# Expert feed-forward, final block: row buffers, per-row semaphores and turn length decoupled from the output buffers

A Trainium2 kernel in raw Bass, reviewed for correctness before it was run.

## The reference

~~~python
import numpy as np
import jax
import jax.numpy as jnp
def _softmax(x, axis=-1):
    return jax.nn.softmax(x, axis=axis)
def _gelu(x):
    return jax.nn.gelu(x, approximate=True)
def _silu(x):
    return jax.nn.silu(x)
def _sigmoid(x):
    return jax.nn.sigmoid(x)
def _layernorm(x, axis=-1, eps=1e-05):
    m = jnp.mean(x, axis=axis, keepdims=True)
    v = jnp.var(x, axis=axis, keepdims=True)
    return (x - m) / jnp.sqrt(v + eps)
def _scatter_add(tgt, idx, src, axis=0):
    return tgt.at[idx].add(src)
def _segment_sum(src, seg, n):
    return jax.ops.segment_sum(src, seg, n)
kernel_name = 'mk_decoder_preln_d1_seqx_r4_8d1f09'
def setup_inputs(seed: int=0):
    np.random.seed(seed)
    _w = jnp.asarray
    def _rec_inputs():
        import jax
        import jax.numpy as jnp
        _rk = jax.random.key(seed)
        x = -0.0003929 + 0.9999 * jax.random.normal(jax.random.fold_in(_rk, 1), (32, 112, 512), jnp.float32)
        _lenS = 112 - jax.random.randint(jax.random.fold_in(_rk, 7), (32,), 0, max(1, 112 // 4) + 1, jnp.int32)
        _lenS2 = 375 - jax.random.randint(jax.random.fold_in(_rk, 8), (32,), 0, max(1, 375 // 4) + 1, jnp.int32)
        _ctx_1024P = jax.random.normal(jax.random.fold_in(_rk, 11), (32, 16, 256), jnp.float32)
        _ctx_1024c = jax.random.dirichlet(jax.random.fold_in(_rk, 511), 0.3 * jnp.ones((16,), jnp.float32), (32, 375))
        _ctx_1024t = jnp.einsum('bsk,bkd->bsd', _ctx_1024c, _ctx_1024P)
        _ctx_1024t = _ctx_1024t * jax.lax.rsqrt(jnp.mean(jnp.square(_ctx_1024t)) + 1e-12) * 0.953939
        ctx_1024 = -0.000494167 + 1.00018 * (_ctx_1024t + 0.3 * jax.random.normal(jax.random.fold_in(_rk, 611), (32, 375, 256), jnp.float32))
        _validS = jnp.arange(112)[None, :] < _lenS[:, None]
        _validS2 = jnp.arange(375)[None, :] < _lenS2[:, None]
        _causal = jnp.tril(jnp.ones((112, 112), dtype=bool))
        mask_BxS2_bf1 = jnp.ones((32, 375), dtype=bool)
        return (x, ctx_1024, mask_BxS2_bf1)
    x, ctx_1024, mask_BxS2_bf1 = _rec_inputs()
    def _L0_attn_setup():
        import jax, jax.numpy as jnp
        import numpy as np
        EMBED_DIM = 512
        NUM_HEADS = 16
        HEAD_DIM = EMBED_DIM // NUM_HEADS
        NUM_KV_GROUPS = 2
        WINDOW = 64
        KV_DIM = NUM_KV_GROUPS * HEAD_DIM
        key = jax.random.key(seed)
        ks = jax.random.split(key, 9)
        B, L, C = (2, 1024, EMBED_DIM)
        s = 1.0 / np.sqrt(C)
        return {'x': jax.random.normal(ks[0], (B, L, C), dtype=jnp.float32), 'Wq': jax.random.normal(ks[1], (C, C), dtype=jnp.float32) * s, 'bq': jnp.zeros((C,), dtype=jnp.float32), 'Wk': jax.random.normal(ks[2], (C, KV_DIM), dtype=jnp.float32) * s, 'bk': jnp.zeros((KV_DIM,), dtype=jnp.float32), 'Wv': jax.random.normal(ks[3], (C, KV_DIM), dtype=jnp.float32) * s, 'bv': jnp.zeros((KV_DIM,), dtype=jnp.float32), 'Wo': jax.random.normal(ks[4], (C, C), dtype=jnp.float32) * s, 'bo': jnp.zeros((C,), dtype=jnp.float32)}
    _L0_attn_all = _L0_attn_setup()
    _L0_attn_in = {k: v for k, v in _L0_attn_all.items() if k in ('Wq', 'bq', 'Wk', 'bk', 'Wv', 'bv', 'Wo', 'bo')}
    del _L0_attn_all
    def _L0_xattn_setup():
        import jax, jax.numpy as jnp
        import numpy as np
        N_HEADS = 16
        N_KV_HEADS = 8
        HEAD_DIM = 128
        D_TEXT = 512
        D_VISION = 256
        GROUPS = N_HEADS // N_KV_HEADS
        key = jax.random.key(seed)
        ks = jax.random.split(key, 6)
        B, T_text, T_vis = (4, 512, 144)
        text_hidden = jax.random.normal(ks[0], (B, T_text, D_TEXT), dtype=jnp.float32)
        vision_tokens = jax.random.normal(ks[1], (B, T_vis, D_VISION), dtype=jnp.float32)
        vision_mask = jnp.ones((B, T_vis), dtype=bool)
        s = 0.02
        Wq = jax.random.normal(ks[2], (D_TEXT, N_HEADS * HEAD_DIM), dtype=jnp.float32) * s
        Wk = jax.random.normal(ks[3], (D_VISION, N_KV_HEADS * HEAD_DIM), dtype=jnp.float32) * s
        Wv = jax.random.normal(ks[4], (D_VISION, N_KV_HEADS * HEAD_DIM), dtype=jnp.float32) * s
        Wo = jax.random.normal(ks[5], (N_HEADS * HEAD_DIM, D_TEXT), dtype=jnp.float32) * s
        return {'text_hidden': text_hidden, 'vision_tokens': vision_tokens, 'vision_mask': vision_mask, 'Wq': Wq, 'Wk': Wk, 'Wv': Wv, 'Wo': Wo}
    _L0_xattn_all = _L0_xattn_setup()
    _L0_xattn_in = {k: v for k, v in _L0_xattn_all.items() if k in ('Wq', 'Wk', 'Wv', 'Wo')}
    del _L0_xattn_all
    def _L0_ffn_setup():
        import jax, jax.numpy as jnp
        import numpy as np
        B, S, H, E = (4, 512, 512, 8)
        key = jax.random.key(seed)
        k_x, k_wg, k_w, k_b = jax.random.split(key, 4)
        x = jax.random.normal(k_x, (B, S, H), dtype=jnp.float32)
        wg = jax.random.normal(k_wg, (H, E), dtype=jnp.float32) * (1.0 / np.sqrt(H))
        W = jax.random.normal(k_w, (E, H, H), dtype=jnp.float32) * (1.0 / np.sqrt(H))
        b = jax.random.normal(k_b, (E, H), dtype=jnp.float32) * 0.01
        return {'x': x, 'wg': wg, 'W': W, 'b': b}
    _L0_ffn_all = _L0_ffn_setup()
    _L0_ffn_in = {k: v for k, v in _L0_ffn_all.items() if k in ('wg', 'W', 'b')}
    del _L0_ffn_all
    return {'x': x, 'ctx_1024': ctx_1024, 'mask_BxS2_bf1': mask_BxS2_bf1, 'L0_attn_Wq': _L0_attn_in['Wq'], 'L0_attn_bq': _L0_attn_in['bq'], 'L0_attn_Wk': _L0_attn_in['Wk'], 'L0_attn_bk': _L0_attn_in['bk'], 'L0_attn_Wv': _L0_attn_in['Wv'], 'L0_attn_bv': _L0_attn_in['bv'], 'L0_attn_Wo': _L0_attn_in['Wo'], 'L0_attn_bo': _L0_attn_in['bo'], 'L0_xattn_Wq': _L0_xattn_in['Wq'], 'L0_xattn_Wk': _L0_xattn_in['Wk'], 'L0_xattn_Wv': _L0_xattn_in['Wv'], 'L0_xattn_Wo': _L0_xattn_in['Wo'], 'L0_ffn_wg': _L0_ffn_in['wg'], 'L0_ffn_W': _L0_ffn_in['W'], 'L0_ffn_b': _L0_ffn_in['b']}
def reference(x, ctx_1024, mask_BxS2_bf1, L0_attn_Wq, L0_attn_bq, L0_attn_Wk, L0_attn_bk, L0_attn_Wv, L0_attn_bv, L0_attn_Wo, L0_attn_bo, L0_xattn_Wq, L0_xattn_Wk, L0_xattn_Wv, L0_xattn_Wo, L0_ffn_wg, L0_ffn_W, L0_ffn_b):
    import jax
    import jax.numpy as jnp
    def _L0_attn_ref(x, Wq, bq, Wk, bk, Wv, bv, Wo, bo):
        import jax, jax.numpy as jnp
        import numpy as np
        EMBED_DIM = 512
        NUM_HEADS = 16
        HEAD_DIM = EMBED_DIM // NUM_HEADS
        NUM_KV_GROUPS = 2
        WINDOW = 64
        KV_DIM = NUM_KV_GROUPS * HEAD_DIM
        B, L, C = x.shape
        W = WINDOW
        H, G, D = (NUM_HEADS, NUM_KV_GROUPS, HEAD_DIM)
        R = H // G
        pad_l = (W - L % W) % W
        xp = jnp.pad(x, ((0, 0), (0, pad_l), (0, 0)))
        Lp = xp.shape[1]
        q = (xp @ Wq + bq).reshape(B, Lp, H, D).transpose(0, 2, 1, 3)
        k = (xp @ Wk + bk).reshape(B, Lp, G, D).transpose(0, 2, 1, 3)
        v = (xp @ Wv + bv).reshape(B, Lp, G, D).transpose(0, 2, 1, 3)
        num_windows = (Lp - W) // (W // 2) + 1
        starts = jnp.arange(num_windows) * (W // 2)
        idx = starts[:, None] + jnp.arange(W)
        qw = q[:, :, idx, :]
        kw = k[:, :, idx, :]
        vw = v[:, :, idx, :]
        qg = qw.reshape(B, R, G, num_windows, W, D)
        scale = 1.0 / np.sqrt(D)
        scores = jnp.einsum('brgnqd,bgnkd->brgnqk', qg, kw) * scale
        attn = jax.nn.softmax(scores, axis=-1)
        og = jnp.einsum('brgnqk,bgnkd->brgnqd', attn, vw)
        o = og.reshape(B, H, num_windows, W, D)
        o = o.transpose(0, 2, 3, 1, 4).reshape(B, num_windows * W, H * D)
        o = o[:, :L, :]
        return o @ Wo + bo
    def _L0_xattn_ref(text_hidden, vision_tokens, vision_mask, Wq, Wk, Wv, Wo):
        import jax, jax.numpy as jnp
        import numpy as np
        N_HEADS = 16
        N_KV_HEADS = 8
        HEAD_DIM = 128
        D_TEXT = 512
        D_VISION = 256
        GROUPS = N_HEADS // N_KV_HEADS
        B, T_text, _ = text_hidden.shape
        T_vis = vision_tokens.shape[1]
        scale = jnp.float32(np.sqrt(HEAD_DIM))
        q = (text_hidden @ Wq).reshape(B, T_text, N_HEADS, HEAD_DIM).transpose(0, 2, 1, 3)
        k = (vision_tokens @ Wk).reshape(B, T_vis, N_KV_HEADS, HEAD_DIM).transpose(0, 2, 1, 3)
        v = (vision_tokens @ Wv).reshape(B, T_vis, N_KV_HEADS, HEAD_DIM).transpose(0, 2, 1, 3)
        k = jnp.repeat(k, GROUPS, axis=1)
        v = jnp.repeat(v, GROUPS, axis=1)
        scores = jnp.einsum('bhtd,bhsd->bhts', q, k) / scale
        mask = vision_mask[:, None, None, :]
        scores = jnp.where(mask, scores, -jnp.inf)
        attn = jax.nn.softmax(scores, axis=-1)
        attn = jnp.nan_to_num(attn, nan=0.0)
        out = jnp.einsum('bhts,bhsd->bhtd', attn, v)
        out = out.transpose(0, 2, 1, 3).reshape(B, T_text, N_HEADS * HEAD_DIM)
        return out @ Wo
    def _L0_ffn_ref(x, wg, W, b):
        import jax, jax.numpy as jnp
        import numpy as np
        B, S, H, E = (4, 512, 512, 8)
        Bv, Sv, Hv = x.shape
        Ev = W.shape[0]
        xt = x.reshape(-1, Hv)
        logits = xt @ wg
        probs = jax.nn.softmax(logits, axis=-1)
        idx = jnp.argmax(probs, axis=-1)
        gate = jnp.take_along_axis(probs, idx[:, None], axis=1)
        onehot = jax.nn.one_hot(idx, Ev, dtype=x.dtype)
        expert_out = jnp.einsum('nh,eoh->neo', xt, W) + b[None, :, :]
        combine = onehot * gate
        out = jnp.einsum('ne,neo->no', combine, expert_out)
        return out.reshape(Bv, Sv, Hv)
    x = x + _L0_attn_ref(_layernorm(x, axis=-1), L0_attn_Wq, L0_attn_bq, L0_attn_Wk, L0_attn_bk, L0_attn_Wv, L0_attn_bv, L0_attn_Wo, L0_attn_bo)
    x = x + _L0_xattn_ref(_layernorm(x, axis=-1), ctx_1024, mask_BxS2_bf1, L0_xattn_Wq, L0_xattn_Wk, L0_xattn_Wv, L0_xattn_Wo)
    x = x + _L0_ffn_ref(_layernorm(x, axis=-1), L0_ffn_wg, L0_ffn_W, L0_ffn_b)
    return x
_drawn_inputs = setup_inputs
def setup_inputs(seed=0):
    import zlib
    import numpy as np
    out = dict(_drawn_inputs(seed))
    spreads = {'L0_attn_bq': (0.0, 0.1),
     'L0_attn_bk': (0.0, 0.8),
     'L0_attn_bv': (0.0, 0.1),
     'L0_attn_bo': (0.0, 0.1)}
    factors = {'L0_xattn_Wq': 2.68, 'L0_ffn_b': 8.0}
    for name, (base, spread) in spreads.items():
        noise = np.random.default_rng([zlib.crc32(name.encode()), seed]).standard_normal(out[name].shape)
        drawn = base * np.exp(spread * noise) if base else spread * noise
        out[name] = jnp.asarray(drawn.astype(out[name].dtype))
    for name, factor in factors.items():
        out[name] = (out[name] * factor).astype(out[name].dtype)
    return out
~~~

## The kernel before

This version passed the check below.

Parts that the change does not touch are left out, as marked.

~~~python
from contextlib import ExitStack, contextmanager
import numpy as np
import concourse.bass as bass
from concourse import mybir
F32 = mybir.dt.float32
F32R = mybir.dt.float32r
I32 = mybir.dt.int32
U32 = mybir.dt.uint32
ALU = mybir.AluOpType
ACT = mybir.ActivationFunctionType
AX = mybir.AxisListType
P = 128
HI, LO = 0, 1
PASSES = ((HI, HI), (HI, LO), (LO, HI))
NEG = 1.0e30
class Turn:
    def __init__(self, at, reg=None):
        self.at, self.reg = at, reg
    def count(self, per, more):
        if self.reg is None:
            return self.at * per + more
        return self.reg * per + (self.at * per + more)
# ... lines 23 to 30 left out
def semaphores(nc, phase):
    used = []
    def sem(name):
        used.append(nc.alloc_semaphore(name=f"{phase}_{name}"))
# ... lines 35 to 76 left out
def window_attention(nc, B, T, x, Wq, bq, Wk, bk, Wv, bv, Wo, bo, x1, h2T, slots, rest):
    C = x.shape[2]
    KC = C // P
    WIN, D = 64, 32
    HEADS = C // D
    R0, R1 = WIN, T - WIN
    QT, KT = WIN // 2 + R1, WIN // 2 + WIN
    TB = 4
    TURNS = B // TB
    SCALE = float(1.0 / np.sqrt(D))
    EPS = 1e-5
    KQ = [("K", 0)] + [("Q", m) for m in range(KC)]
    HEAD = [[("N", s) for s in range(TB)] + KQ]
    FULL = [
# ... lines 91 to 95 left out
    FIRST = [[f for f in fs if not (f[0] == "A" and s < 1 or f[0] == "O" and s < 2 or f[0] == "M" and s < 3)]
             for s, fs in enumerate(FULL)]
    LAST = [[f for f in fs if f[0] not in "NKQ"] for fs in FULL]
    TAIL = [[("O", 0), ("A", 0), ("M", 0)], [("O", 1), ("M", 1)], [("M", 2)]]
    fills = Fills(HEAD, FIRST, FULL, LAST, TAIL, TURNS, 4)
    AHEAD = [[0, 1], [2], [3], []]
    HALVED = "KQVWANM"
    def back(turn, s, n):
        return (turn, s - n) if s >= n else (turn.before(), s - n + TB)
    with ExitStack() as stack:
        def sb(name, shape, dt=F32):
            return stack.enter_context(nc.sbuf_tensor(f"w_{name}", shape, dt))
# ... lines 108 to 135 left out
        R = slots.shape[1]
# ... lines 137 to 140 left out
        def bank(name):
            return stack.enter_context(nc.psum_tensor(f"w_{name}", [P, 512], F32))
# ... lines 143 to 169 left out
        N_KV = 2
# ... lines 171 to 173 left out
        with nc.Block() as block:
            loop = TURNS - 2
            @block.sync
            def _(sp):
# ... lines 178 to 180 left out
                def load_xa(turn, s, free):
                    n = row(turn, s)
                    if free is not None:
                        sp.wait_ge(h1_ready, free)
                        sp.nop(nofuse=True)
                    sp.dma_start(xa[:, s, :], x[bass.ds(n, 1)].rearrange("a t c -> (a t) c")).then_inc(xa_in[s], 16)
                def load_xr(turn, s):
                    n = row(turn, s)
                    if not (turn.reg is None and turn.at == 0):
# ... lines 190 to 192 left out
                        sp.nop(nofuse=True)
                    sp.dma_start(xr[:, s, :], x[bass.ds(n, 1)].rearrange("a t c -> (a t) c")).then_inc(xr_in[s], 16)
                for s in range(TB):
                    load_xa(Turn(0), s, None)
# ... lines 197 to 212 left out
                def store_x1(turn, s, at, f):
# ... lines 214 to 216 left out
                    sp.nop(nofuse=True)
                    sp.dma_start(x1[bass.ds(n, 1)].rearrange("a t c -> (a t) c"), xr[:, s, :]).then_inc(x1_out[s], 16)
                def store_h2(turn, s, at, f):
                    t = turn.count(TB * T, (s - 1) * T)
# ... lines 221 to 223 left out
                    for a in (HI, LO):
                        sp.dma_start(h2T[a, :, :, bass.ds(t, 2 * T)].rearrange("c p t -> p c t"),
                                      hs[:, s // 2, a].bitcast(F32)).then_inc(h2_out[s // 2], 16)
                def stores(turn, s, fs):
# ... lines 228 to 233 left out
                SLOTS = slots_t.shape[1]
                assert 4 * TURNS <= SLOTS < 4 * TURNS + 4
                def clear_slots(turn):
                    n = turn.count(4, 0)
                    n = sp.snap(n) if turn.reg is not None else n
                    sp.dma_start(slots_t[:, bass.ds(n, 4), :], blank[:]).then_inc(blank_out, 16)
                def turn_of(turn, last=False):
                    for s, fs in enumerate(fills.lists[fills.which(turn)]):
# ... lines 242 to 253 left out
                for s, fs in enumerate(TAIL):
                    stores(Turn(TURNS), s, fs)
                sp.dma_start(slots_t[:, 4 * TURNS:SLOTS, :], blank[:, 0:SLOTS - 4 * TURNS, :]).then_inc(blank_out, 16)
                sp.dma_start(rest.rearrange("(n p) c -> p n c", p=P), blank[:, :, 0:C]).then_inc(blank_out, 16)
                sp.wait_ge(blank_out, 16 * (TURNS + 2))
# ... lines 259 to 262 left out
            B_ALL = 16 * (KC + 5)
# ... lines 264 to 549 left out
            def _(pe):
# ... lines 551 to 555 left out
                def fill(turn, f):
                    kind, n = f
                    k = fills.free(turn, f)
                    if not (isinstance(k, int) and k == 0):
                        pe.wait_ge(fill_done, k)
                        if turn.reg is not None and (kind in "KOW" or (kind, n) == ("A", 0)):
                            pe.nop(nofuse=True)
                    out = ps_f[fills.bank(turn, f)]
# ... lines 564 to 586 left out
                    elif kind == "A":
                        at, s = back(turn, n, 1)
                        pe.wait_ge(pT_lo, at.count(8, 2 * s + 2))
                        if s == 0:
                            pe.wait_ge(fill_done, fills.until(at, ("W", 1)))
                        rows = out[:, 0:KC * T].rearrange("p (c t) -> p c t", c=KC)
                        for w, (lo, hi) in enumerate(((0, R0), (R0, T))):
                            last = product(rows[:, :, lo:hi],
                                           [(vd[:, a, s, w, q, :],
                                             pT[:, b_].rearrange("p (c q) t -> p q c t", q=2)[:, q, :, lo:hi])
# ... lines 597 to 648 left out
def cross_attention(nc, half, B, T, S, h2T, ctx, mask, Wq, Wk, Wv, Wo, base, result):
    D = 128
    C = h2T.shape[1] * P
    KC = C // P
    CD = ctx.shape[2]
    CC = CD // P
    G = 4
    H = 2 * G
    SE = S + S % 2
    CHUNKS = [(k, min(P, SE - k)) for k in range(0, SE, P)]
    NKC = len(CHUNKS)
    WIDE = NKC * P
    assert 0 < SE - S or S % 2 == 0
    T2 = 2 * T
    TURNS = B // 2
    SCALE = float(1.0 / np.sqrt(D))
    mdt = mask.dtype
    LATE = [("Q", 0, 3), ("K", 0, 3), ("V", 0, 1), ("V", 0, 2)]
    FULL = [
# ... lines 668 to 676 left out
    HEAD = [f for f in [("C", 0, 0), ("C", 0, 1)] + [("K", 0, g) for g in range(G)] + [("V", 0, c) for c in range(NKC)] +
            [("C", 1, 0), ("C", 1, 1)] + [("Q", 0, g) for g in range(G)] if f not in LATE]
    FIRST = [[f for f in fs if f[0] != "O"] for fs in FULL]
    LAST = [[f for f in fs if f[0] == "O" or f in LATE or (f[0] in "KV" and f[1] == 1)] for fs in FULL]
    TAIL = [("O", 0, 0), ("O", 0, 1)]
    NF = sum(map(len, FULL))
    NF0 = sum(map(len, FIRST))
    BASE = len(HEAD) + NF0 - NF
# ... lines 685 to 701 left out
    def made(turn, fill):
        return fills_until(turn if fill[1] == 1 or fill in LATE else turn.before(), fill)
    def fills_of(turn):
        steps = LAST if turn.at == TURNS - 1 else FIRST if turn.at == 0 and turn.reg is None else FULL
# ... lines 706 to 718 left out
    with ExitStack() as stack:
        def sb(name, shape, dt=F32):
            return stack.enter_context(nc.sbuf_tensor(f"x{half}_{name}", shape, dt))
# ... lines 722 to 744 left out
        def bank(name):
            return stack.enter_context(nc.psum_tensor(f"x{half}_{name}", [P, 512], F32))
# ... lines 747 to 764 left out
        WIDTH = 512
# ... lines 766 to 772 left out
        W_KV, W_Q, W_ALL = 2 * CC, 2 * CC + KC * H * D // WIDTH, len(stages)
# ... lines 774 to 778 left out
        SLOTS = len(slots)
# ... lines 780 to 785 left out
        with nc.Block() as block:
            turns_in_loop = TURNS - 2
            @block.sync
            def _(sp):
                def load_ctx(turn, odd, waits):
# ... lines 791 to 795 left out
                    sp.dma_start(ctxn[:, odd, 0:S // P, :],
                                 ctx[bass.ds(b, 1), 0:whole, :].rearrange("a (c p) d -> p (a c) d", p=P)) \
                        .then_inc(ctx_in[odd], 16)
                    sp.dma_start(ctxn[0:S - whole, odd, NKC - 1, :],
                                 ctx[bass.ds(b, 1), whole:S, :].rearrange("a p d -> (a p) d")) \
                        .then_inc(ctx_in[odd], 16)
                    sp.dma_start(mraw[:, odd], mask[bass.ds(b, 1), :].to_broadcast([T, S])).then_inc(mask_in[odd], 16)
                def load_x(turn, waits):
                    t = sp.snap(turn.count(T2, 0)) if turn.reg is not None else turn.count(T2, 0)
# ... lines 805 to 807 left out
                    for a in (HI, LO):
                        sp.dma_start(x2[:, a].bitcast(F32), h2T[a, :, :, bass.ds(t, T2)].rearrange("c p t -> p c t")) \
                            .then_inc(x_in, 16)
                def row(turn, n):
                    b = turn.count(2, n)
                    return bass.ds(sp.snap(b) if turn.reg is not None else b, 1)
                def load_base(turn):
                    for n in range(2):
                        b = row(turn, n)
                        if turn.reg is not None or turn.at > 0:
                            sp.wait_ge(stored[n], turn.count(16, 0))
                            sp.nop(nofuse=True)
# ... lines 820 to 826 left out
                for n, (src, _) in enumerate(stages):
                    if n >= SLOTS:
                        sp.wait_ge(w_lo, n - SLOTS + 1)
                    sp.dma_start(slots[n % SLOTS], src).then_inc(w_in[n % SLOTS], 16)
                    if n == 2 * CC - 1:
                        sp.wait_ge(padded, 1)
# ... lines 833 to 881 left out
            def source(f, b):
# ... lines 883 to 885 left out
                if kind == "V":
                    rows = CHUNKS[n][1]
                    return b[0:rows, 0:G * D], [v[0:rows, odd, a, n, :] for a in (HI, LO)]
                if kind == "Q":
                    return (b[:, 0:2 * T2].rearrange("p (h t) -> p h t", h=2),
# ... lines 891 to 893 left out
            def _(act):
                def split(n):
                    act.wait_ge(w_in[n % SLOTS], 16 * (n // SLOTS + 1))
                    act.activation(stages[n][1][:, HI], slots[n % SLOTS], ACT.Copy).then_inc(w_hi, 1)
                def fill(turn, f, before, b):
                    act.wait_ge(fill_ready, before + 1)
# ... lines 900 to 946 left out
            def _(dve):
# ... lines 948 to 952 left out
                def split(n):
                    dst = stages[n][1]
                    dve.wait_ge(w_hi, n + 1)
                    dve.tensor_tensor(dst[:, LO], slots[n % SLOTS], dst[:, HI].bitcast(F32), ALU.subtract) \
                        .then_inc(w_lo, 1)
                def fill(turn, f, before, b):
# ... lines 959 to 1041 left out
            def _(pe):
# ... lines 1043 to 1048 left out
                def fill(turn, f, before, b, fed):
# ... lines 1050 to 1055 left out
                    if kind == "C":
                        for c, (k, rows) in enumerate(CHUNKS):
                            last = pe.transpose(out[:, k:k + rows], ctxn[0:rows, odd, c, n * P:(n + 1) * P],
                                                ident[0:rows, 0:rows])
                        last.then_inc(fill_ready, 1)
                        return
# ... lines 1062 to 1064 left out
                    elif kind == "V":
                        k, rows = CHUNKS[n]
                        groups = [[(out[0:rows, 0:G * D], ctxT[:, odd, a, c, k:k + rows], wv[:, b_, c, :])
                                   for c in range(CC) for a, b_ in PASSES]]
                    elif kind == "Q":
# ... lines 1070 to 1113 left out
                def pv(turn, s):
# ... lines 1115 to 1118 left out
                    if not (turn.reg is None and turn.at == 0 and s == 0):
                        pe.wait_ge(o_lo, turn.count(8, s))
                    jobs = [(v[0:rows, odd, a, c, g * D:(g + 1) * D], pT[0:rows, s % 2, b_, c, :])
                            for c, (_, rows) in enumerate(CHUNKS) for a, b_ in PASSES]
                    for m, (w, x) in enumerate(jobs):
                        last = pe.matmul(ps_o[:, 0:T2], w, x, start=m == 0, stop=m == len(jobs) - 1)
# ... lines 1125 to 1157 left out
def expert_ffn(nc, B, T, x2, wg, W, b, slots, out):
    C = x2.shape[2]
    R = slots.shape[1]
    MEAN, RSTD, GATE, TOKEN = range(C, C + 4)
    KC = C // P
    E = W.shape[0]
    TILES = B * T // P
    SLOTS = TILES + E - 1
    EPS = 1e-5
    BF16 = mybir.dt.bfloat16
    with ExitStack() as stack:
        def sb(name, shape, dt=F32, to=stack):
            return to.enter_context(nc.sbuf_tensor(f"m_{name}", shape, dt))
        sem = stack.enter_context(semaphores(nc, "m"))
        wT = sb("wT", [P, 2, KC, E, C], F32R)
        owner = sb("owner", [P, SLOTS], I32)
        ident = sb("ident", [P, P])
        with ExitStack() as inner:
            def ib(name, shape, dt=F32):
                return sb(name, shape, dt, inner)
            def bank(name):
                return inner.enter_context(nc.psum_tensor(f"m_{name}", [P, 512], F32))
            tokens = ib("tokens", [P, TILES, R])
            hn = ib("hn", [P, 4, C])
            hT = ib("hT", [P, 2, KC, P])
            wgs = ib("wgs", [P, KC, E])
            logits = ib("logits", [P, TILES, E])
            order = ib("order", [P, TILES, E])
            before = ib("before", [P, TILES, E])
            best = ib("best", [P, TILES])
            total = ib("total", [P, TILES])
            chosen = ib("chosen", [P, TILES, E], BF16)
            slotf = ib("slotf", [P, TILES])
            slot = ib("slot", [P, TILES], U32)
            number = ib("number", [P, 2, 1, E])
            start = ib("start", [P, E])
            ownerf = ib("ownerf", [P, SLOTS])
            lower = ib("lower", [P, P], BF16)
            ones = ib("ones", [P, P], BF16)
            room = hT[:].rearrange("p a c t -> p (a c t)")
            N1, N2 = TILES * E, SLOTS * E
            like, places = (room[:, k * N1:(k + 1) * N1].rearrange("p (t e) -> p t e", e=E) for k in range(2))
            ends, steps = (room[:, 2 * N1 + k * N2:2 * N1 + (k + 1) * N2].rearrange("p (t e) -> p t e", e=E)
                           for k in range(2))
            assert 2 * (N1 + N2) <= 2 * C
            power = ib("power", [P, 1])
            st = ib("st", [P, 4, 6])
            mv = ib("mv", [P, 4, 2])
            rs = ib("rs", [P, 4, 1])
            ps = [bank(f"a{n}") for n in range(4)]
            ps_l = [bank(f"l{n}") for n in range(2)]
# ... lines 1209 to 1218 left out
            TURNS = TILES // 4
# ... lines 1220 to 1222 left out
            with nc.Block() as block:
                @block.sync
                def _(sp):
                    x2_t = x2.rearrange("b t c -> (b t) c").rearrange("(n p) c -> p n c", p=P)
                    def load_x(turn, half):
                        n = turn.count(4, 2 * half)
                        n = sp.snap(n) if turn.reg is not None else n
                        if turn.at > 0:
                            sp.wait_ge(x_in[half], turn.count(16, 0))
                            sp.nop(nofuse=True)
                        sp.dma_start(tokens[:, bass.ds(n, 2), 0:C], x2_t[:, bass.ds(n, 2), :]).then_inc(x_in[half], 16)
                    def load_w(turn, o):
                        n = turn.count(1, 0)
                        n = sp.snap(n) if turn.reg is not None else n
                        if turn.at > 0:
                            sp.wait_ge(w_ready, turn.count(KC, o - KC + 1))
                            sp.nop(nofuse=True)
                        sp.dma_start(hn[:, o, :], W[bass.ds(n, 1), o * P:(o + 1) * P, :].rearrange("a p h -> (a p) h")) \
                            .then_inc(w_in[o], 16)
                    for half in range(2):
# ... lines 1243 to 1254 left out
                def _(pool):
# ... lines 1256 to 1282 left out
                    pool.wait_ge(logit_ps, 2 * TURNS)
                    pool.iota(steps.rearrange("p t e -> p (t e)"), pattern=[[1, SLOTS], [0, E]], base=0,
                              channel_multiplier=0, allow_small_or_imprecise_dtypes=True).then_inc(tri_done, 1)
                    pool.wait_ge(tri_done, 4)
                    pool.wait_ge(slots_ready, 1)
                    for t in range(TILES):
                        pool.indirect_dma_start(out=slots, out_offset=bass.IndirectOffsetOnAxis(ap=slot[:, t:t + 1], axis=0),
                                                in_=tokens[:, t, :], in_offset=None).then_inc(scattered, 16)
                    pool.wait_ge(scattered, 16 * TILES)
                @block.scalar
                def _(act):
# ... lines 1294 to 1301 left out
                    def fill_w(turn, o):
                        act.wait_ge(w_ready, turn.count(KC, o + 1))
                        dst = wT[:, HI, :, bass.ds(turn.count(1, 0), 1), o * P:(o + 1) * P]
                        act.activation(dst.rearrange("p c a o -> p (c a) o"), ps[o][:].rearrange("p (c t) -> p c t", c=KC),
                                       ACT.Copy).then_inc(w_hi, 1)
# ... lines 1307 to 1317 left out
                def _(dve):
# ... lines 1319 to 1324 left out
                    def stats(turn, half):
# ... lines 1326 to 1329 left out
                        for k in range(2):
                            src = tokens[:, bass.ds(turn.count(4, 2 * half + k), 1), 0:C].rearrange("p a c -> p (a c)")
                            dve.bn_stats(st[:, 2 * half + k, :], src).then_inc(st_ready, 1)
                        for k in range(2):
# ... lines 1334 to 1336 left out
                    def normal(turn, half):
# ... lines 1338 to 1341 left out
                        for src, col in ((mv[:, two, 0:1], MEAN), (rs[:, two, :], RSTD)):
                            last = dve.tensor_copy(tokens[:, bass.ds(n, 2), col:col + 1], src)
                        last.then_inc(kept, 1)
                        if not (turn.reg is None and turn.at == 0):
                            dve.wait_ge(hT_ps, turn.count(2, half - 1))
                            dve.nop(nofuse=True)
                        for k in range(2 * half, 2 * half + 2):
                            src = tokens[:, bass.ds(turn.count(4, k), 1), 0:C].rearrange("p a c -> p (a c)")
                            last = dve.tensor_scalar(hn[:, k, :], src, mv[:, k, 0:1], rs[:, k, :],
                                                     ALU.subtract, ALU.mult)
                        last.then_inc(hn_ready, 1)
                    def keep_logits(turn, half):
                        dve.wait_ge(logit_ps, turn.count(2, half + 1))
                        dve.tensor_copy(logits[:, bass.ds(turn.count(4, 2 * half), 2), :],
                                        ps_l[half][:, 0:2 * E].rearrange("p (k e) -> p k e", k=2)).then_inc(logit_ready, 1)
                    def turn_of(turn):
# ... lines 1358 to 1363 left out
                    def fill_w(turn, o):
                        dve.wait_ge(w_hi, turn.count(KC, o + 1))
                        hi, lo = (wT[:, a, :, bass.ds(turn.count(1, 0), 1), o * P:(o + 1) * P]
                                  .rearrange("p c a o -> p (c a) o") for a in (HI, LO))
                        dve.tensor_tensor(lo, ps[o][:].rearrange("p (c t) -> p c t", c=KC), hi.bitcast(F32),
# ... lines 1369 to 1399 left out
                    link(dve.tensor_reduce(total[:], places, AX.X, ALU.add))
                    dve.reciprocal(tokens[:, :, GATE:GATE + 1].rearrange("p t a -> p (t a)"), total[:])
                    dve.wait_ge(ranked, 1)
                    inside, each = (ps_r[k][:, 0:TILES * E].rearrange("p (t e) -> p t e", e=E) for k in range(2))
# ... lines 1404 to 1419 left out
                    dve.tensor_copy(slot[:], slotf[:]).then_inc(slots_ready, 1)
                    link(dve.tensor_tensor(ends, steps, over_t(past, SLOTS), ALU.is_ge))
                    link(dve.tensor_reduce(ownerf[:], ends, AX.X, ALU.add))
                    link(dve.tensor_scalar(ownerf[:], ownerf[:], float(E - 1), None, ALU.min))
                    link(dve.tensor_copy(owner[:], ownerf[:]))
                    with dve.Fori(0, E) as j:
                        for o in range(KC):
                            fill_w(Turn(0, j), o)
                @block.tensor
                def _(pe):
                    pe.wait_ge(const_done, 2)
                    def rows(turn, half):
                        pe.wait_ge(hn_ready, turn.count(2, half + 1))
                        if not (turn.reg is None and turn.at == 0):
                            pe.wait_ge(hT_ready, turn.count(2, half - 1))
                        for k in range(2 * half, 2 * half + 2):
                            for c in range(KC):
                                last = pe.transpose(ps[k][:, c * P:(c + 1) * P], hn[:, k, c * P:(c + 1) * P], ident[:])
                        last.then_inc(hT_ps, 1)
                    def router(turn, half):
                        pe.wait_ge(hT_ready, turn.count(2, half + 1))
                        if not (turn.reg is None and turn.at == 0):
                            pe.wait_ge(logit_ready, turn.count(2, half - 1))
                        for k in range(2):
                            for c in range(KC):
                                last = pe.matmul(ps_l[half][:, k * E:(k + 1) * E], hT[:, k, c, :], wgs[:, c, :],
                                                 start=c == 0, stop=c == KC - 1)
                        last.then_inc(logit_ps, 1)
                    def turn_of(turn):
                        for half in range(2):
                            rows(turn, half)
                            if not (turn.reg is None and turn.at == 0 and half == 0):
                                router(*previous(turn, half))
                    def fill_w(turn, o):
                        pe.wait_ge(w_in[o], turn.count(16, 16))
                        if turn.at > 0:
                            pe.wait_ge(w_lo, turn.count(KC, o - KC + 1))
                        for c in range(KC):
                            last = pe.transpose(ps[o][:, c * P:(c + 1) * P], hn[:, o, c * P:(c + 1) * P], ident[:])
                        last.then_inc(w_ready, 1)
                    pe.wait_ge(wg_in, 16)
                    turn_of(Turn(0))
                    with pe.Fori(0, TURNS - 1) as j:
                        turn_of(Turn(1, j))
                    router(Turn(TURNS - 1), 1)
                    pe.wait_ge(chosen_ready, 1)
                    pe.wait_ge(tri_done, 2)
                    rhs = chosen[:].rearrange("p t e -> p (t e)")
                    pe.matmul(ps_r[0][:, 0:TILES * E], lower[:], rhs, start=True, stop=True)
                    pe.matmul(ps_r[1][:, 0:TILES * E], ones[:], rhs, start=True, stop=True).then_inc(ranked, 1)
                    for o in range(KC):
                        fill_w(Turn(0), o)
                    with pe.Fori(0, E - 1) as j:
                        for o in range(KC):
                            fill_w(Turn(1, j), o)
        with ExitStack() as inner:
            def ib(name, shape, dt=F32):
                return sb(name, shape, dt, inner)
            def bank(name):
                return inner.enter_context(nc.psum_tensor(f"m_{name}", [P, 512], F32))
            bias = ib("bias", [P, E, C])
            rows = ib("rows", [P, 4, R])
            h = ib("h", [P, 2, C])
            rT = ib("rT", [P, 2, 2, KC, P], F32R)
            y = ib("y", [P, 4, C])
            ps_t = [bank(f"t{n}") for n in range(2)]
            ps_y = [bank(f"y{n}") for n in range(2)]
            bias_in = sem("bias_in")
            rows_in = [sem(f"rows_in{n}") for n in range(4)]
            out_done = [sem(f"out_done{n}") for n in range(4)]
            h_ready, rT_ready, rT_hi, rT_lo = sem("h_ready"), sem("rT_ready"), sem("rT_hi"), sem("rT_lo")
            y_ps, y_biased, y_ready = sem("y_ps"), sem("y_biased"), sem("y_ready")
            TURNS, REST = SLOTS // 4, SLOTS % 4
            assert REST >= 2
            slots_t = slots.rearrange("(n p) c -> n p c", p=P)
            def later(turn, k, d):
                return Turn(turn.at + (k + d) // 4, turn.reg), (k + d) % 4
            def exists(turn, k):
                return turn.reg is not None or turn.at * 4 + k < SLOTS
            def is_first(turn, k, n):
                return turn.reg is None and turn.at * 4 + k < n
            def all_turns(eng, step):
                for k in range(4):
                    step(Turn(0), k)
                with eng.Fori(0, TURNS - 1) as j:
                    for k in range(4):
                        step(Turn(1, j), k)
                for k in range(REST):
                    step(Turn(TURNS), k)
            with nc.Block() as block:
                @block.sync
                def _(sp):
                    def load(turn, k):
                        n = turn.count(4, k)
                        n = sp.snap(n) if turn.reg is not None else n
                        if not is_first(turn, k, 4):
                            sp.wait_ge(out_done[k], turn.count(16, 0))
                            sp.nop(nofuse=True)
                        sp.dma_start(rows[:, k, :], slots_t[bass.ds(n, 1)].rearrange("a p c -> (a p) c")) \
                            .then_inc(rows_in[k], 16)
                        if is_first(turn, k, 4) and k == 3:
                            sp.dma_start(bias[:].rearrange("p e o -> p (e o)"),
                                         b.rearrange("e o -> (e o)").rearrange("(a n) -> a n", a=1)
                                         .to_broadcast([P, E * C])).then_inc(bias_in, 16)
                    all_turns(sp, load)
                @block.gpsimd
                def _(pool):
                    def scatter(turn, k):
                        pool.wait_ge(y_ready, turn.count(4, k + 1))
                        pool.nop(nofuse=True)
                        pool.indirect_dma_start(
                            out=out, out_offset=bass.IndirectOffsetOnAxis(
                                ap=rows[:, k, TOKEN:TOKEN + 1].bitcast(U32), axis=0),
                            in_=y[:, k, :], in_offset=None).then_inc(out_done[k], 16)
                    all_turns(pool, scatter)
                    for k in range(4):
                        pool.wait_ge(out_done[k], 16 * (TURNS + (k < REST)))
                @block.scalar
                def _(act):
                    def copy_rT(turn, k):
                        act.wait_ge(rT_ready, turn.count(4, k + 1))
                        if not is_first(turn, k, 2):
                            act.wait_ge(y_ps, turn.count(4, k - 1))
                        act.activation(rT[:, k % 2, HI], ps_t[k % 2][:].rearrange("p (c t) -> p c t", c=KC), ACT.Copy) \
                            .then_inc(rT_hi, 1)
                    all_turns(act, copy_rT)
                @block.vector
                def _(dve):
                    def normal(turn, k):
                        dve.wait_ge(rows_in[k], turn.count(16, 16))
                        if not is_first(turn, k, 2):
                            dve.wait_ge(rT_ready, turn.count(4, k - 1))
                        dve.tensor_scalar(h[:, k % 2, :], rows[:, k, 0:C], rows[:, k, MEAN:MEAN + 1],
                                          rows[:, k, RSTD:RSTD + 1], ALU.subtract, ALU.mult).then_inc(h_ready, 1)
                    def copy_rT(turn, k):
                        dve.wait_ge(rT_hi, turn.count(4, k + 1))
                        dve.tensor_tensor(rT[:, k % 2, LO], ps_t[k % 2][:].rearrange("p (c t) -> p c t", c=KC),
                                          rT[:, k % 2, HI].bitcast(F32), ALU.subtract).then_inc(rT_lo, 1)
                    def finish(turn, k):
                        e = dve.value_load(owner[0:1, bass.ds(turn.count(4, k), 1)], min_val=0, max_val=E - 1)
                        dve.wait_ge(y_ps, turn.count(4, k + 1))
                        if not is_first(turn, k, 4):
                            dve.wait_ge(out_done[k], turn.count(16, 0))
                        dve.tensor_tensor(y[:, k, :], ps_y[k % 2][:],
                                          bias[:, bass.ds(e, 1), :].rearrange("p a o -> p (a o)"), ALU.add) \
                            .then_inc(y_biased, 1)
                        dve.wait_ge(y_biased, turn.count(4, k + 1))
                        dve.nop(nofuse=True)
                        dve.scalar_tensor_tensor(out=y[:, k, :], in0=y[:, k, :], scalar=rows[:, k, GATE:GATE + 1],
                                                 in1=rows[:, k, 0:C], op0=ALU.mult, op1=ALU.add).then_inc(y_ready, 1)
                    def step(turn, k):
                        if exists(*later(turn, k, 2)):
                            normal(*later(turn, k, 2))
                        if exists(*later(turn, k, 1)):
                            copy_rT(*later(turn, k, 1))
                        finish(turn, k)
                    normal(Turn(0), 0)
                    normal(Turn(0), 1)
                    copy_rT(Turn(0), 0)
                    dve.wait_ge(bias_in, 16)
                    all_turns(dve, step)
                @block.tensor
                def _(pe):
                    def transpose(turn, k):
                        pe.wait_ge(h_ready, turn.count(4, k + 1))
                        if not is_first(turn, k, 2):
                            pe.wait_ge(rT_lo, turn.count(4, k - 1))
                        for c in range(KC):
                            last = pe.transpose(ps_t[k % 2][:, c * P:(c + 1) * P], h[:, k % 2, c * P:(c + 1) * P], ident[:])
                        last.then_inc(rT_ready, 1)
                    def product(turn, k):
                        e = pe.value_load(owner[0:1, bass.ds(turn.count(4, k), 1)], min_val=0, max_val=E - 1)
                        pe.wait_ge(rT_lo, turn.count(4, k + 1))
                        if not is_first(turn, k, 2):
                            pe.wait_ge(y_biased, turn.count(4, k - 1))
                        jobs = [(a, b_, c) for c in range(KC) for a, b_ in PASSES]
                        for m, (a, b_, c) in enumerate(jobs):
                            last = pe.matmul(ps_y[k % 2][:], rT[:, k % 2, a, c, :],
                                             wT[:, b_, c, bass.ds(e, 1), :].rearrange("p a o -> p (a o)"),
                                             start=m == 0, stop=m == len(jobs) - 1)
                        last.then_inc(y_ps, 1)
                    def step(turn, k):
                        if exists(*later(turn, k, 1)):
                            transpose(*later(turn, k, 1))
                        product(turn, k)
                    transpose(Turn(0), 0)
                    all_turns(pe, step)
def decoder_block(nc, x, ctx_1024, mask, attn_Wq, attn_bq, attn_Wk, attn_bk, attn_Wv, attn_bv, attn_Wo, attn_bo,
                  xattn_Wq, xattn_Wk, xattn_Wv, xattn_Wo, ffn_wg, ffn_W, ffn_b, out):
    B, T, C = x.shape
    S = ctx_1024.shape[1]
    E = ffn_W.shape[0]
    N = B * T
    rows = (N // P + E - 1) * P
    R = C + 4
    def scratch(name, shape):
        return nc.dram_tensor(name, shape, F32, kind="Internal").ap()
    x1 = scratch("x1", [B, T, C])
    h2T = scratch("h2T", [2, C // P, P, N])
    x1_half = scratch("x1_half", [B, T, C])
    x2 = scratch("x2", [B, T, C])
    slots = scratch("slots", [rows, R])
    window_attention(nc, B, T, x, attn_Wq, attn_bq, attn_Wk, attn_bk, attn_Wv, attn_bv, attn_Wo, attn_bo, x1, h2T,
                     slots, out[N:])
    for half, (base, result) in enumerate(((x1, x1_half), (x1_half, x2))):
        cross_attention(nc, half, B, T, S, h2T, ctx_1024, mask, xattn_Wq, xattn_Wk, xattn_Wv, xattn_Wo, base, result)
    expert_ffn(nc, B, T, x2, ffn_wg, ffn_W, ffn_b, slots, out)
_INS = ['x', 'ctx_1024', 'mask_BxS2_bf1', 'L0_attn_Wq', 'L0_attn_bq', 'L0_attn_Wk', 'L0_attn_bk', 'L0_attn_Wv',
        'L0_attn_bv', 'L0_attn_Wo', 'L0_attn_bo', 'L0_xattn_Wq', 'L0_xattn_Wk', 'L0_xattn_Wv', 'L0_xattn_Wo',
        'L0_ffn_wg', 'L0_ffn_W', 'L0_ffn_b']
_OUTS = [((32 * 112 + 4 * P, 512), 'float32')]
def kernel(**inputs):
    import numpy as _np
    import concourse.bacc as _bacc
    from concourse import mybir as _mybir
    from concourse.bass_utils import run_bass_kernel_spmd as _run
    nc = _bacc.Bacc("TRN2", target_bir_lowering=False, num_devices=1)
    arrays, args = {}, []
    for name in _INS:
        a = _np.ascontiguousarray(inputs[name])
        arrays[f"in_{name}_dram"] = a
        args.append(nc.dram_tensor(f"in_{name}_dram", a.shape, _mybir.dt.from_np(a.dtype), kind="ExternalInput").ap())
    for i, (shape, dtype) in enumerate(_OUTS):
        dt = _mybir.dt.from_np(_np.dtype(dtype))
        args.append(nc.dram_tensor(f"out_{i}_dram", shape, dt, kind="ExternalOutput").ap())
# ... lines 1645 to 1647 left out
    B, T, C = inputs['x'].shape
    return got[0][:B * T].reshape(B, T, C)
~~~

## The change

The last block of `expert_ffn` takes token slots through load, normalise, transpose, expert product, bias and gate, and scatter. The change lengthens a turn from four slots to eight (`U = 8`) and gives `rows` eight buffers, so slot loads can run further ahead of the compute. The output buffers `y` stay at four (`Y = 4`), indexed by `k % Y`. Each `y` buffer is guarded by the completion of the scatter four slots earlier.

~~~diff
--- before.py
+++ after.py
@@ -1476,97 +1476,100 @@
             def ib(name, shape, dt=F32):
                 return sb(name, shape, dt, inner)
             def bank(name):
                 return inner.enter_context(nc.psum_tensor(f"m_{name}", [P, 512], F32))
+            U = 8
+            Y = 4
             bias = ib("bias", [P, E, C])
-            rows = ib("rows", [P, 4, R])
+            rows = ib("rows", [P, U, R])
             h = ib("h", [P, 2, C])
             rT = ib("rT", [P, 2, 2, KC, P], F32R)
-            y = ib("y", [P, 4, C])
+            y = ib("y", [P, Y, C])
             ps_t = [bank(f"t{n}") for n in range(2)]
             ps_y = [bank(f"y{n}") for n in range(2)]
             bias_in = sem("bias_in")
-            rows_in = [sem(f"rows_in{n}") for n in range(4)]
-            out_done = [sem(f"out_done{n}") for n in range(4)]
+            rows_in = [sem(f"rows_in{n}") for n in range(U)]
+            out_done = [sem(f"out_done{n}") for n in range(U)]
             h_ready, rT_ready, rT_hi, rT_lo = sem("h_ready"), sem("rT_ready"), sem("rT_hi"), sem("rT_lo")
             y_ps, y_biased, y_ready = sem("y_ps"), sem("y_biased"), sem("y_ready")
-            TURNS, REST = SLOTS // 4, SLOTS % 4
+            TURNS, REST = SLOTS // U, SLOTS % U
             assert REST >= 2
             slots_t = slots.rearrange("(n p) c -> n p c", p=P)
             def later(turn, k, d):
-                return Turn(turn.at + (k + d) // 4, turn.reg), (k + d) % 4
+                return Turn(turn.at + (k + d) // U, turn.reg), (k + d) % U
             def exists(turn, k):
-                return turn.reg is not None or turn.at * 4 + k < SLOTS
+                return turn.reg is not None or turn.at * U + k < SLOTS
             def is_first(turn, k, n):
-                return turn.reg is None and turn.at * 4 + k < n
+                return turn.reg is None and turn.at * U + k < n
             def all_turns(eng, step):
-                for k in range(4):
+                for k in range(U):
                     step(Turn(0), k)
                 with eng.Fori(0, TURNS - 1) as j:
-                    for k in range(4):
+                    for k in range(U):
                         step(Turn(1, j), k)
                 for k in range(REST):
                     step(Turn(TURNS), k)
             with nc.Block() as block:
                 @block.sync
                 def _(sp):
                     def load(turn, k):
-                        n = turn.count(4, k)
+                        n = turn.count(U, k)
                         n = sp.snap(n) if turn.reg is not None else n
-                        if not is_first(turn, k, 4):
+                        if not is_first(turn, k, U):
                             sp.wait_ge(out_done[k], turn.count(16, 0))
                             sp.nop(nofuse=True)
                         sp.dma_start(rows[:, k, :], slots_t[bass.ds(n, 1)].rearrange("a p c -> (a p) c")) \
                             .then_inc(rows_in[k], 16)
-                        if is_first(turn, k, 4) and k == 3:
+                        if is_first(turn, k, U) and k == 3:
                             sp.dma_start(bias[:].rearrange("p e o -> p (e o)"),
                                          b.rearrange("e o -> (e o)").rearrange("(a n) -> a n", a=1)
                                          .to_broadcast([P, E * C])).then_inc(bias_in, 16)
                     all_turns(sp, load)
                 @block.gpsimd
                 def _(pool):
                     def scatter(turn, k):
-                        pool.wait_ge(y_ready, turn.count(4, k + 1))
+                        pool.wait_ge(y_ready, turn.count(U, k + 1))
                         pool.nop(nofuse=True)
                         pool.indirect_dma_start(
                             out=out, out_offset=bass.IndirectOffsetOnAxis(
                                 ap=rows[:, k, TOKEN:TOKEN + 1].bitcast(U32), axis=0),
-                            in_=y[:, k, :], in_offset=None).then_inc(out_done[k], 16)
+                            in_=y[:, k % Y, :], in_offset=None).then_inc(out_done[k], 16)
                     all_turns(pool, scatter)
-                    for k in range(4):
+                    for k in range(U):
                         pool.wait_ge(out_done[k], 16 * (TURNS + (k < REST)))
                 @block.scalar
                 def _(act):
                     def copy_rT(turn, k):
-                        act.wait_ge(rT_ready, turn.count(4, k + 1))
+                        act.wait_ge(rT_ready, turn.count(U, k + 1))
                         if not is_first(turn, k, 2):
-                            act.wait_ge(y_ps, turn.count(4, k - 1))
+                            act.wait_ge(y_ps, turn.count(U, k - 1))
                         act.activation(rT[:, k % 2, HI], ps_t[k % 2][:].rearrange("p (c t) -> p c t", c=KC), ACT.Copy) \
                             .then_inc(rT_hi, 1)
                     all_turns(act, copy_rT)
                 @block.vector
                 def _(dve):
                     def normal(turn, k):
                         dve.wait_ge(rows_in[k], turn.count(16, 16))
                         if not is_first(turn, k, 2):
-                            dve.wait_ge(rT_ready, turn.count(4, k - 1))
+                            dve.wait_ge(rT_ready, turn.count(U, k - 1))
                         dve.tensor_scalar(h[:, k % 2, :], rows[:, k, 0:C], rows[:, k, MEAN:MEAN + 1],
                                           rows[:, k, RSTD:RSTD + 1], ALU.subtract, ALU.mult).then_inc(h_ready, 1)
                     def copy_rT(turn, k):
-                        dve.wait_ge(rT_hi, turn.count(4, k + 1))
+                        dve.wait_ge(rT_hi, turn.count(U, k + 1))
                         dve.tensor_tensor(rT[:, k % 2, LO], ps_t[k % 2][:].rearrange("p (c t) -> p c t", c=KC),
                                           rT[:, k % 2, HI].bitcast(F32), ALU.subtract).then_inc(rT_lo, 1)
                     def finish(turn, k):
-                        e = dve.value_load(owner[0:1, bass.ds(turn.count(4, k), 1)], min_val=0, max_val=E - 1)
-                        dve.wait_ge(y_ps, turn.count(4, k + 1))
-                        if not is_first(turn, k, 4):
-                            dve.wait_ge(out_done[k], turn.count(16, 0))
-                        dve.tensor_tensor(y[:, k, :], ps_y[k % 2][:],
+                        e = dve.value_load(owner[0:1, bass.ds(turn.count(U, k), 1)], min_val=0, max_val=E - 1)
+                        dve.wait_ge(y_ps, turn.count(U, k + 1))
+                        if not is_first(turn, k, Y):
+                            before, m = later(turn, k, -Y)
+                            dve.wait_ge(out_done[m], before.count(16, 16))
+                        dve.tensor_tensor(y[:, k % Y, :], ps_y[k % 2][:],
                                           bias[:, bass.ds(e, 1), :].rearrange("p a o -> p (a o)"), ALU.add) \
                             .then_inc(y_biased, 1)
-                        dve.wait_ge(y_biased, turn.count(4, k + 1))
+                        dve.wait_ge(y_biased, turn.count(U, k + 1))
                         dve.nop(nofuse=True)
-                        dve.scalar_tensor_tensor(out=y[:, k, :], in0=y[:, k, :], scalar=rows[:, k, GATE:GATE + 1],
+                        dve.scalar_tensor_tensor(out=y[:, k % Y, :], in0=y[:, k % Y, :], scalar=rows[:, k, GATE:GATE + 1],
                                                  in1=rows[:, k, 0:C], op0=ALU.mult, op1=ALU.add).then_inc(y_ready, 1)
                     def step(turn, k):
                         if exists(*later(turn, k, 2)):
                             normal(*later(turn, k, 2))
@@ -1580,19 +1583,19 @@
                     all_turns(dve, step)
                 @block.tensor
                 def _(pe):
                     def transpose(turn, k):
-                        pe.wait_ge(h_ready, turn.count(4, k + 1))
+                        pe.wait_ge(h_ready, turn.count(U, k + 1))
                         if not is_first(turn, k, 2):
-                            pe.wait_ge(rT_lo, turn.count(4, k - 1))
+                            pe.wait_ge(rT_lo, turn.count(U, k - 1))
                         for c in range(KC):
                             last = pe.transpose(ps_t[k % 2][:, c * P:(c + 1) * P], h[:, k % 2, c * P:(c + 1) * P], ident[:])
                         last.then_inc(rT_ready, 1)
                     def product(turn, k):
-                        e = pe.value_load(owner[0:1, bass.ds(turn.count(4, k), 1)], min_val=0, max_val=E - 1)
-                        pe.wait_ge(rT_lo, turn.count(4, k + 1))
+                        e = pe.value_load(owner[0:1, bass.ds(turn.count(U, k), 1)], min_val=0, max_val=E - 1)
+                        pe.wait_ge(rT_lo, turn.count(U, k + 1))
                         if not is_first(turn, k, 2):
-                            pe.wait_ge(y_biased, turn.count(4, k - 1))
+                            pe.wait_ge(y_biased, turn.count(U, k - 1))
                         jobs = [(a, b_, c) for c in range(KC) for a, b_ in PASSES]
                         for m, (a, b_, c) in enumerate(jobs):
                             last = pe.matmul(ps_y[k % 2][:], rT[:, k % 2, a, c, :],
                                              wT[:, b_, c, bass.ds(e, 1), :].rearrange("p a o -> p (a o)"),
~~~

## The check

The check is the build for the chip, then a run in the instruction-level simulator with its race detector on. The run must end, and the outputs must be finite and agree with the reference within bounds. The ways it can end:

A. it passes
B. a data race: two accesses to the same memory (SBUF, PSUM or DRAM) that nothing orders, a PSUM bank conflict among them
C. a semaphore race: a wait that different increments can meet, or an increment or clear that is not ordered with a wait and can change what the wait sees
D. deadlock or hang: instructions wait on each other for ever, whether the build finds the cycle, the simulator stops, or the run times out
E. NaN or inf turns up in an output or on the way
F. wrong values: finite, but they differ from the reference by more than the check allows
G. a read of memory that was never written or still holds another tile's data, or an access out of bounds
H. the build refuses the kernel: no space, an operand or instruction that the hardware rules do not allow, or a check of the builder such as low-precision accumulation
I. the chip stops the program with an error

## The review, before the run

Sizes: B·T = 3584, so TILES = 28, E = 8 and SLOTS = 35. With U = 8, TURNS = 4 and REST = 3, so `assert REST >= 2` holds. `all_turns` covers 8 unrolled slots, 3 loop trips of 8 and 3 tail slots, which is 35.

**`y` reuse (least trusted place).** `finish` for slot n writes `y[:, k % Y, :]`, which scatter n−4 reads. The guard is `before, m = later(turn, k, -Y)`, then `dve.wait_ge(out_done[m], before.count(16, 16))`.
- For k = 0..3 in the loop, (k−4)//8 = −1 and (k−4)%8 = k+4. `Turn(0, j)` then waits for 16j+16, the increment that scatter (turn j, k+4) makes.
- For k = 4..7, `before` is the same turn and m = k−4. The wait is 16j+32, which is turn j+1's scatter.
- Unrolled turn 0, k = 4..7: waits for 16 on `out_done[0..3]`. Slots 0..3 are skipped by `is_first(turn, k, Y)`.
- Tail, `Turn(4)`, k = 0..2: waits for 64 on `out_done[4..6]`, which have had four scatters.
- 8 is a multiple of 4, so `k % Y` equals n % 4 across turn borders and in the tail.

**Spare output rows.** Empty slots come from `blank`, which is copied four slots at a time. If their token numbers follow n % 4, as the 4·P extra rows suggest, scatters n and n+4 may write the same rows. They are ordered: `finish(n+4)` waits for scatter n, and Pool issues n+4 only after `y_ready`. At most four scatters are in flight, as before.

**`rows`.** Load n waits for `out_done[k] >= turn.count(16, 0)`, the completion of scatter n−8. That scatter follows `y_ready`, so DVE's GATE and residual reads and Pool's TOKEN read are finished. The first eight loads need no wait. The bias load still goes out once, at k = 3 of turn 0.

**Semaphore races.** `out_done[m]` now has two waiters with different phases. Scatter (t+1, m) needs load (t+1, m), which waited for the previous increment. It also follows DVE's wait in `finish` for the slot four after (t, m). No later increment can satisfy an earlier wait. `rows_in[k]` is chained through the same load. Final waits are 80 for k < 3 and 64 for the rest, matching five and four scatters.

**Other counters.** `h_ready`, `rT_ready`, `rT_hi`, `rT_lo`, `y_ps`, `y_biased` and `y_ready` rise once per slot. Their waits use `turn.count(U, ...)`, giving the same global n as before. The buffers and banks indexed by `k % 2` keep their parity because U is even.

**Look-ahead.** Steps 6 and 7 of the last loop trip prepare `Turn(2, j)` slots 0 and 1, global slots 32 and 33, which exist. In the tail, `exists` stops at slot 35.

**Deadlock.** Load n needs scatter n−8, and `finish(n)` needs scatter n−4. DVE prepares only two slots ahead and PE one, so no cycle forms.

**Space.** `rows` grows by 4·516·4 = 8256 bytes per partition. wT 131072, bias 16384, rows 16512, h 4096, rT 8192, y 8192 and small tensors total about 185 KB. The first inner scope needs about 206 KB and already fits. If the allocator stacks in order, the second scope (about 53 KB) still overlays only `tokens` (57792 bytes), whose DMAs were waited for in the earlier block. PSUM is unchanged.

**Semaphores and registers.** Eight more semaphores are allocated against the 256 on the core, of which some are reserved. SP gets more `snap` values in the loop, and DVE and PE more `value_load` values, but their live ranges are short. The omitted allocator lines leave a small residual risk.

**Names, numerics, reads.** `before` and `m` are local to `finish` and disturb nothing. The arithmetic and its order per slot are the same. Every `rows` slice is loaded before DVE reads it, through `rows_in[k]`.

Chances: A 93%, B 2%, C 1%, D 1%, E 0.5%, F 1%, G 0.5%, H 1%, I 0%.

Forecast: A.

## The result

The version passed the check.

## Which parts matter

Each of these was run through the same check:

- the change without its part at lines 1533 to 1542 (from `in_=y[:, k, :], in_offset=None).then_inc(out_done[k], 16)`) of the kernel before: was refused by the build ("IndexError: index 4 for dimension 1 is out of range [0, 4) for [128, 4, 512]. Note bass does not support negative indexing. /   line 1527, in expert_ffn: @block.gpsimd /   line 1536, in _: all_turns(pool, scatter)")
- the change without its part at lines 1559 to 1594 (from `e = dve.value_load(owner[0:1, bass.ds(turn.count(4, k), 1)], min_val=0`) of the kernel before: was refused by the build ("IndexError: index 4 for dimension 1 is out of range [0, 4) for [128, 4, 512]. Note bass does not support negative indexing. /   line 1582, in _: all_turns(dve, step) /   line 1505, in all_turns: step(Turn(0), k)")

## Why

With 28 token tiles and 8 experts, `SLOTS` is 35. `U = 8` gives `TURNS` 4 and `REST` 3, so `assert REST >= 2` holds and `all_turns` covers 8 + 3·8 + 3 = 35 slots.

**Which `y` buffer.** DVE writes and Pool's scatter reads `y[:, k % Y, :]`. U is a multiple of Y, so `k % Y` equals the global slot number modulo 4, across turn borders and in the tail. The two runs with a part left out decide that this index is needed. With the old `y[:, k, :]` back, in the scatter or in the part that holds `finish`, the build refused with "IndexError: index 4 for dimension 1 is out of range [0, 4) for [128, 4, 512]". The first index above 3 comes in the unrolled first turn.

**When a `y` buffer is free.** The last reader of the buffer for slot n is scatter n−4. The line is `dve.wait_ge(out_done[m], before.count(16, 16))`, with `before, m = later(turn, k, -Y)`.
- In loop trip j, k = 0 to 3 gives `Turn(0, j)` and m = k + 4, so the wait is for 16j + 16. That is the (j+1)th scatter on that semaphore.
- k = 4 to 7 gives the same turn and m = k − 4, so the wait is for 16j + 32.
- In the unrolled turn, slots 4 to 7 wait for 16 on `out_done[0..3]`.
- The tail waits for 64 on `out_done[4..6]`.

Keeping the old `out_done[k]`, `turn.count(16, 0)` beside the new index would wait only for scatter n−8. DVE could then overwrite a `y` buffer that scatter n−4 still reads, which is a race (not run). Using `before.count(16, 0)` would ask for one scatter too few, with the same effect (not run).

**`rows`.** Load n waits for `out_done[k]` at `turn.count(16, 0)`, the end of scatter n−8. That scatter waited for `y_ready`, which follows DVE's last read of the row, and it reads TOKEN itself. Eight buffers and a distance of eight agree. Loads now depend on scatter n−8 rather than n−4, which is where the extra run-ahead comes from.

**Two waiters on one semaphore.** SP and DVE both wait on `out_done`, half a turn apart. Scatter n+8 cannot be issued before load n+8, which waited for scatter n, nor before `finish(n+4)`, which did too. So a later increment cannot meet an earlier wait, and no two scatters on one semaphore are in flight together. The DMA page of the Trainium skill asks for one semaphore per in-flight slot; eight semaphores keep that.

**Per-slot counters.** `h_ready`, `rT_ready`, `rT_hi`, `rT_lo`, `y_ps`, `y_biased` and `y_ready` rise once per slot, so every wait must scale by U. A left-over `turn.count(4, ...)` would ask for too small a count from the first loop trip on and could let the waiting engine start early (not run by itself). `k % 2` keeps its parity because U is even.

**Output rows.** The extra 4·P rows suggest that empty slots four apart may scatter to the same rows. With `Y = 4`, `finish(n+4)` waits for scatter n, which orders them. How `blank` is filled is left out, so whether they overlap is not settled.

**Not settled.** Both partial runs stopped at the build, so neither exercised the changed waits or counts. The pass of the whole, with the race detector on, and the arithmetic above support those. No timing is shown.

## On a chip

No run on a chip is shown, so neither correctness there nor the gain from loading further ahead is measured. By the code, each reuse of `rows` or `y` waits for a full multiple of 16 on a semaphore with one scatter in flight. The Trainium skill's DMA page says the full count is what means the data has landed.

## The review in hindsight

The forecast was right. The deciding step was the `y` reuse section, which worked out `later(turn, k, -Y)` for k below 4, k from 4 to 7, the unrolled turn and the tail, and got the exact count of the scatter four slots earlier each time. It named this as the least trusted place, and it is where a deep buffer and a shallow one with different reuse distances meet.

The semaphore-race paragraph was the second needed step: it showed that the next increment of `out_done[m]` cannot come before either waiter has passed. The space estimate also holds up: the second scope's total of about 185 KB is below the first scope's.

The remark on spare output rows was rightly conditional, since the filling of `blank` is left out. No real flaw stands out.

## What to carry to other kernels

When one buffer group is deepened and another is not, write down the reuse distance of each and check that every wait names the semaphore and count of that distance, in the first turn, both halves of a loop trip and the tail. Check that the turn length is a multiple of every smaller buffer count, so that `k % Y` still follows the global slot. A leftover index may be refused by the build, as both partial runs here were, but a build refusal does not test the wait counts beside it. Keep one DMA in flight per semaphore, as the Trainium skill's DMA page advises.
